# A change to a kernel

A Trainium2 kernel in raw Bass for eight cores. Each change is traced through the code before it is run; then its result is given, and at the end why.

## The inputs

From the reference program:

~~~python
kernel_name = 'mk_prb_d2_jaxref_1024_3c4736'
~~~

The reference program's inputs, by name, type and shape, before any split over the cores:

~~~text
L0_attn_x: float32 [8, 2048, 1024]
L0_attn_gamma: float32 [1024]
L0_attn_w_q: float32 [1024, 128]
L0_attn_w_kv: float32 [1024, 256]
L0_attn_w_out: float32 [128, 1024]
L0_ffn_Wr: float32 [1024, 8]
L0_ffn_br: float32 [8]
L0_ffn_W1: float32 [8, 1024, 4096]
L0_ffn_b1: float32 [8, 4096]
L0_ffn_W2: float32 [8, 4096, 1024]
L0_ffn_b2: float32 [8, 1024]
L1_attn_W_Q: float32 [32, 1024, 32]
L1_attn_W_K: float32 [32, 1024, 32]
L1_attn_W_V: float32 [2048, 1024, 1]
L1_attn_W_O: float32 [2048, 1, 1024]
L1_attn_b_Q: float32 [32, 32]
L1_attn_b_K: float32 [32, 32]
L1_attn_b_V: float32 [2048, 1]
L1_attn_virtual_k: float32 [16, 32, 32]
L1_attn_virtual_v: float32 [16, 2048, 1]
L1_ffn_W1: float32 [4096, 1024]
L1_ffn_b1: float32 [4096]
L1_ffn_W2: float32 [1024, 4096]
L1_ffn_b2: float32 [1024]
~~~

## The kernel

This version passes the check below. Parts that the changes do not touch are left out, as marked.

~~~python
import numpy as np
import ml_dtypes
from contextlib import ExitStack
import concourse.bass as bass
import concourse.mybir as mybir
from concourse.bass_utils import run_bass_kernel_spmd
F32 = mybir.dt.float32
BF16 = mybir.dt.bfloat16
I32 = mybir.dt.int32
U8 = mybir.dt.uint8
AX = mybir.AxisListType.X
OP = mybir.AluOpType
ACT = mybir.ActivationFunctionType
D = 1024
DT = 8
VKV = 16
ROT_BASE = 10000.0
EXP_SHIFT = -20.0
QSC = 0.25
L1QSC = 32.0 ** -0.5
bfdt = ml_dtypes.bfloat16
SLOTS = 128
# ... lines 23 to 29 stand in the diff
    c["ident16"] = np.eye(128, dtype=np.float32).astype(bfdt)
    c["ones_row_bf"] = np.ones((1, 128), dtype=np.float32).astype(bfdt)
    pos = np.arange(T, dtype=np.float64)
    freq = ROT_BASE ** (np.arange(16, dtype=np.float64) / 16.0)
    ang = pos[None, :] / freq[(np.arange(128) % 16)][:, None]
# ... lines 35 to 42 left out
    c["pflip"] = pf.astype(bfdt)
# ... lines 44 to 58 left out
CSHAPES = dict(ident32=(128, 128, F32), ident16=(128, 128, BF16),
               ones_row_bf=(1, 128, BF16),
               pflip=(128, 128, BF16),
# ... lines 62 to 65 left out
T = 2048
NT = T // 128
NCH = T // 512
def build():
    nc = bass.Bass("TRN2", target_bir_lowering=False)
    dt = nc.dram_tensor
    x_in = dt("x", [T, D], F32, kind="ExternalInput").ap()
# ... lines 73 to 84 left out
    wvf1 = dt("L1_WV", [D, 2048], F32, kind="ExternalInput").ap()
# ... lines 86 to 101 left out
    o_out = dt("o", [T, D], F32, kind="ExternalOutput").ap()
    xn_rows = dt("xn_rows", [T, D], BF16, kind="Internal").ap()
    xs = dt("xs", [NTILE * SLOTS, D], BF16, kind="Internal").ap()
    ys = dt("ys", [NTILE * SLOTS, D], F32, kind="Internal").ap()
    q_sc = dt("q_sc", [8, 128, T], BF16, kind="Internal").ap()
    k_sc = dt("k_sc", [8, 128, T + VKV], BF16, kind="Internal").ap()
# ... lines 108 to 114 left out
    def sbl(st, name, shape, ty, **kw):
        count[0] += 1
        return st.enter_context(nc.sbuf_tensor(f"{name}_{count[0]}", list(shape), ty, **kw))
    live_sems = []
    def sem(name):
        live_sems.append(nc.alloc_semaphore(name=name))
        return live_sems[-1]
# ... lines 122 to 126 left out
    xnT = sbl(st_xn, "xnT", (128, DT, T), BF16, side="right")
    acc = sbl(st_acc, "acc", (128, NT, D), F32, side="right")
    consts = {nm: sbl(es, "s_" + nm, (p_, f_), ty) for nm, (p_, f_, ty) in CSHAPES.items()}
# ... lines 130 to 132 left out
    gate = sbl(es, "gate", (128, NT), F32)
    slot_i = sbl(es, "slot_i", (128, NT), I32)
# ... lines 135 to 145 left out
    PS = [pA[:, 0:512], pA[:, 512:1024], pB[:, 0:512], pB[:, 512:1024],
          pC[:, 0:512], pC[:, 512:1024], pD[:, 0:512], pD[:, 512:1024]]
    PSB = [p.bitcast(BF16) for p in PS]
    ident32, ident16 = consts["ident32"], consts["ident16"]
    ones_row_bf, ones_row_f32 = consts["ones_row_bf"], consts["ones_sq_f32"][0:1, :]
    def phase_setup(d_x):
# ... lines 152 to 154 left out
        with ExitStack() as st:
# ... lines 156 to 165 left out
            with nc.Block() as block:
                @block.sync
                def _(sp):
                    for nm in CSHAPES:
                        sp.dma_start(out=consts[nm][:], in_=ci[nm]).then_inc(d_const, 16)
                    for g in range(4):
                        sp.dma_start(out=acc[:, 4 * g:4 * g + 4, :],
                                     in_=x_in.rearrange("(i p) d -> p i d", p=128)[:, 4 * g:4 * g + 4, :]
                                     ).then_inc(d_x[g], 16)
                    sp.wait_ge(d_const, 16 * len(CSHAPES))
# ... lines 176 to 190 left out
                def _(pe):
                    pe.wait_ge(d_const, 16 * len(CSHAPES))
                    pe.wait_ge(d_par, 16 * 7)
                    for k, (src, dst, p_) in enumerate(todo):
                        if k >= 2:
                            pe.wait_ge(v_ev, k - 1)
                        pe.matmul(PS[k % 2][:, 0:p_], lhsT=src, rhs=ident32[0:p_, 0:p_],
                                  start=True, stop=True).then_inc(p_tr, 1)
                @block.vector
                def _(dve):
                    for k, (src, dst, p_) in enumerate(todo):
                        dve.wait_ge(p_tr, k + 1)
                        dve.tensor_copy(dst, PS[k % 2][:, 0:p_]).then_inc(v_ev, 1)
                    dve.wait_ge(d_par, 16 * 7)
                    dve.wait_ge(v_ev, len(todo))
                    for a in range(DT):
                        dve.tensor_scalar(out=wqkv_b[:, a, 0:128], in0=wqf[:, a, 0:128],
                                          scalar1=gamma_c[:, a:a + 1], scalar2=QSC,
                                          op0=OP.mult, op1=OP.mult)
# ... lines 210 to 225 stand in the diff
            std = sbl(st, "ln_std", (128, NT), F32)
            rstd = sbl(st, "ln_rstd", (128, NT), F32)
            nmr = sbl(st, "ln_nmr", (128, NT), F32)
            s_col = sbl(st, "ln_scol", (128, NT), F32)
# ... lines 230 to 259 stand in the diff
                        act.wait_ge(v_var, g + 1)
                        act.activation(std[:, 4 * g:4 * g + 4], vare[:, 4 * g:4 * g + 4],
                                       ACT.Sqrt).then_inc(a_sd, 1)
                        act.wait_ge(v_rs, g + 1)
# ... lines 264 to 289 stand in the diff
                            dve.drain()
                            for i in range(4 * g, 4 * g + 4):
                                dve.bn_aggr(mv[:, i, :], stats[:, i % 4, :, :].rearrange("p a b -> p (a b)"))
                            dve.drain()
                            dve.tensor_scalar(out=vare[:, 4 * g:4 * g + 4], in0=mv[:, 4 * g:4 * g + 4, 1],
                                              scalar1=1e-5, scalar2=None, op0=OP.add).then_inc(v_var, 1)
                        if g >= 1:
                            for i in range(4 * g - 4, 4 * g):
                                dve.wait_ge(p_xt, i + 1)
                                dve.tensor_copy(xnT[:, :, i * 128:(i + 1) * 128],
                                                PSB[i % 4].rearrange("p (a t) -> p a t", a=DT)
                                                ).then_inc(v_xt, 1)
                        if g < 4:
                            dve.wait_ge(a_sd, g + 1)
                            dve.reciprocal(rstd[:, 4 * g:4 * g + 4], std[:, 4 * g:4 * g + 4])
                            dve.drain()
# ... lines 306 to 321 stand in the diff
                        pe.wait_ge(a_xn, i + 1)
                        if i >= 4:
                            pe.wait_ge(v_xt, i - 3)
                        for a in range(DT):
                            ins = pe.transpose(PSB[i % 4][:, a * 128:(a + 1) * 128],
                                               xnb[:, i % 4, a * 128:(a + 1) * 128], ident16[:])
                        ins.then_inc(p_xt, 1)
    def tern_src(k):
        return (w1_1 if k < 16 else w2_1)[:, (k % 16) * 2048:(k % 16 + 1) * 2048]
    def tern_dst(k):
        return (w1t_sc if k < 16 else w2t_sc)[:, (k % 16) * 2048:(k % 16 + 1) * 2048]
    def phase_l0_state(s_tok, qT, q_tok, M_b, M_c, redc):
        d_bd, v_one, d_z, v_z = sem("st_dbd"), sem("st_one"), sem("st_dz"), sem("st_vz")
        d_t, a_ab = [sem("st_dt0"), sem("st_dt1")], sem("st_aab")
        p_q, a_q, v_kv, p_st, p_tr, a_tr = (sem("st_pq"), sem("st_aq"), sem("st_vkv"), sem("st_pst"),
                                            sem("st_ptr"), sem("st_atr"))
        with ExitStack() as st:
# ... lines 339 to 342 left out
            wbuf = sbl(st, "wbuf", (128, 2, 2048), F32)
            wabs = sbl(st, "wabs", (128, 2048), BF16)
            zrow = sbl(st, "zrow", (128, D), BF16)
            with nc.Block() as block:
                @block.sync
                def _(sp):
                    sp.dma_start(out=bdmask[:], in_=bdmask_in).then_inc(d_bd, 16)
                    for k in range(TERN_A):
                        if k >= 2:
                            sp.wait_ge(a_ab, k - 1)
                        sp.dma_start(out=wbuf[:, k % 2, :], in_=tern_src(k)).then_inc(d_t[k % 2], 16)
# ... lines 354 to 361 left out
                def _(pe):
                    def project(i):
                        if i >= 2:
                            pe.wait_ge(a_q, i - 1)
                        for a in range(DT):
                            ins = pe.matmul(PS[5 + i % 2][:, 0:384], lhsT=xnT[:, a, i * 128:(i + 1) * 128],
# ... lines 368 to 395 left out
                def _(act):
                    act.wait_ge(v_one, 1)
                    for i in range(NT + 1):
                        if i < NT:
# ... lines 400 to 404 left out
                            act.activation(q_tok[:, i, :], ps[:, 0:128], ACT.Copy,
                                           scale=s_tok[:, i:i + 1]).then_inc(a_q, 1)
# ... lines 407 to 417 left out
                def _(dve):
                    dve.memset(vx[:, :, :, 16:17], 1.0).then_inc(v_one, 1)
                    dve.memset(zrow[:], 0.0).then_inc(v_z, 1)
                    for i in range(NT):
# ... lines 422 to 424 left out
                        for hf in range(2):
                            ins = dve.tensor_tensor(
# ... lines 427 to 447 left out
        d_wo, d_y, g_x = sem("o_dwo"), sem("o_dy"), sem("o_gx")
        d_t, a_ab, v_rd, p_rd = [sem("o_dt0"), sem("o_dt1")], sem("o_aab"), sem("o_vrd"), sem("o_prd")
# ... lines 450 to 464 left out
                def _(sp):
                    for k in range(TERN_A, 32):
                        j = k - TERN_A
                        if j >= 2:
                            sp.wait_ge(a_ab, j - 1)
                        sp.dma_start(out=wbuf[:, j % 2, :], in_=tern_src(k)).then_inc(d_t[j % 2], 16)
                @block.gpsimd
                def _(pool):
                    pool.dma_start(out=wo_b[:], in_=wo0).then_inc(d_wo, 16)
                    for i in range(NT):
                        pool.wait_ge(a_y, i + 1)
                        pool.tensor_tensor(out=acc[:, i, :], in0=acc[:, i, :], in1=yat[:, i % 2, :],
                                           op=OP.add).then_inc(g_x, 1)
                        pool.wait_ge(g_x, i + 1)
                        pool.dma_start(out=o_out[i * 128:(i + 1) * 128, :], in_=acc[:, i, :]).then_inc(d_y, 16)
                    pool.wait_ge(d_y, 16 * NT)
# ... lines 481 to 575 left out
    def phase_route():
        d_rc, d_xr = sem("r_dc"), sem("r_dxr")
        d_sc = [sem(f"r_dsc{j}") for j in range(4)]
        p_lg, v_df, a_ex, v_oh, p_rk, v_sl, v_tb = (sem("r_plg"), sem("r_vdf"), sem("r_aex"), sem("r_voh"),
                                                    sem("r_prk"), sem("r_vsl"), sem("r_vtb"))
        with ExitStack() as st:
# ... lines 582 to 606 left out
            with nc.Block() as block:
                @block.sync
                def _(sp):
                    for nm in RSHAPES:
                        sp.dma_start(out=rc[nm][:], in_=ci[nm]).then_inc(d_rc, 16)
                    sp.dma_start(out=xn_tok[:], in_=xn_rows.rearrange("(i p) d -> p i d", p=128)
                                 ).then_inc(d_xr, 16)
# ... lines 614 to 636 left out
                def _(act):
                    act.wait_ge(v_df, 1)
                    act.activation(ex[:], df[:], ACT.Exp).then_inc(a_ex, 1)
                @block.vector
                def _(dve):
# ... lines 642 to 694 left out
                    dve.drain()
                    dve.tensor_reduce(et[:, 1:NTILE + 1], past[:], AX, OP.add)
                    dve.drain()
                    dve.tensor_scalar(out=et[:, 1:NTILE + 1], in0=et[:, 1:NTILE + 1], scalar1=7.0, scalar2=None,
                                      op0=OP.min)
                    dve.drain()
                    dve.tensor_tensor(out=ch[:], in0=et[:, 1:NTILE + 1], in1=et[:, 0:NTILE], op=OP.not_equal)
                    dve.drain()
# ... lines 703 to 705 left out
                    dve.drain()
                    dve.tensor_tensor(out=at[:], in0=at[:], in1=ch[:], op=OP.add)
                    dve.drain()
# ... lines 709 to 711 left out
                    dve.tensor_scalar(out=etab_i[0:1, 2, :], in0=et[0:1, 1:NTILE + 1], scalar1=16384.0, scalar2=None,
                                      op0=OP.mult).then_inc(v_tb, 1)
                @block.gpsimd
                def _(pool):
                    pool.wait_ge(d_xr, 16)
                    pool.wait_ge(v_sl, 1)
                    for i in range(NT):
                        if i >= 4:
                            pool.wait_ge(d_sc[i % 4], 16 * (i // 4))
                        pool.indirect_dma_start(
                            out=xs[:, :], out_offset=bass.IndirectOffsetOnAxis(ap=slot_i[:, i:i + 1], axis=0),
                            in_=xn_tok[:, i, :], in_offset=None).then_inc(d_sc[i % 4], 16)
                    for j in range(4):
                        pool.wait_ge(d_sc[j], 16 * NT // 4)
    def turn_piece(dve, k, j, wbuf, tbuf, tlow, d_t, d_ts, v_tt):
        dve.wait_ge(d_t[j % 2], 16 * (j // 2 + 1))
        if j >= 1:
            dve.wait_ge(v_tt, j)
        dve.tensor_scalar(out=tlow[:], in0=wbuf[:, j % 2, :], scalar1=thr[:, k // 16, 1:2], scalar2=None, op0=OP.is_lt)
        if j >= 2:
            dve.wait_ge(d_ts[j % 2], 16 * (j // 2))
        dve.drain()
        dve.scalar_tensor_tensor(out=tbuf[:, j % 2, :], in0=wbuf[:, j % 2, :], scalar=thr[:, k // 16, 0:1],
                                 in1=tlow[:], op0=OP.is_gt, op1=OP.subtract).then_inc(v_tt, 1)
    def phase_moe():
        d_w1 = [sem(f"m_dw1{c}") for c in range(8)]
        d_w2 = [sem(f"m_dw2{c}") for c in range(8)]
        d_b2, d_b1, d_xs = [[sem(f"m_{n}{s}") for s in range(2)] for n in ("db2", "db1", "dxs")]
        d_y = [sem("m_dy0"), sem("m_dy1")]
        p_x, v_x, p_1, a_1, p_2, v_y = sem("m_px"), sem("m_vx"), sem("m_p1"), sem("m_a1"), sem("m_p2"), sem("m_vy")
# ... lines 742 to 748 stand in the diff
            tlow = sbl(st, "tlow", (128, 2048), BF16)
            W1b = sbl(st, "W1b", (128, 8, DT, 512), BF16)
            W2b = sbl(st, "W2b", (128, 8, 4, D), BF16)
            xr = sbl(st, "xr", (128, 2, D), BF16)
            xsT = sbl(st, "xsT", (128, 2, DT, SLOTS), BF16)
            h = sbl(st, "h", (128, NH, 4, SLOTS), BF16)
            b1t = sbl(st, "b1t", (128, 2, 32), F32)
            b2t = sbl(st, "b2t", (1, 2, D), BF16)
            yst = sbl(st, "yst", (128, 2, D), F32)
            with nc.Block() as block:
# ... lines 759 to 798 left out
                def _(sp):
                    for t in range(-1, NTILE + 1):
                        n = t + 1
                        if n < NTILE:
# ... lines 803 to 808 left out
                            with sp.register(f"b1_at{n}") as br:
                                sp.reg_load(br, etab_i[0:1, 2, n:n + 1])
                                b1_at = sp.snap(br, donate=True, min_val=0, max_val=7 * 16384, out_of_modulus=4)
                                sp.dma_start(out=b1t[:, n % 2, :], in_=b1_0[bass.ds(b1_at, 16384)].bitcast(F32)
                                             .rearrange("(p f) -> p f", p=128)).then_inc(d_b1[n % 2], 16)
                        for j in pieces(t):
                            if j >= 2:
                                sp.wait_ge(v_tt, j - 1)
                            sp.dma_start(out=wbuf[:, j % 2, :], in_=tern_src(j)).then_inc(d_t[j % 2], 16)
                            if j >= 1:
# ... lines 819 to 825 stand in the diff
                            y = t - 1
                            sp.wait_ge(v_y, 2 * (y + 1))
                            sp.dma_start(out=ys[y * SLOTS:(y + 1) * SLOTS, :], in_=yst[:, y % 2, :]
# ... lines 829 to 835 stand in the diff
                        pe.wait_ge(d_xs[t % 2], 16 * (t // 2 + 1))
                        if t >= 1:
                            pe.wait_ge(v_x, t)
                        for a in range(DT):
                            ins = pe.transpose(PSB[3][:, a * 128:(a + 1) * 128],
                                               xr[:, t % 2, a * 128:(a + 1) * 128], ident16[:])
                        ins.then_inc(p_x, 1)
                    def first(u):
# ... lines 844 to 849 left out
                        for f in range(4):
                            for a in range(DT):
                                ins = pe.matmul(PS[u % 3][:, f * SLOTS:(f + 1) * SLOTS],
                                                lhsT=W1b[:, c, a, f * 128:(f + 1) * 128],
                                                rhs=xsT[:, t % 2, a, :], start=(a == 0), stop=(a == DT - 1))
                        ins.then_inc(p_1, 1)
                    def second(w):
# ... lines 857 to 863 left out
                        for dch in range(2):
# ... lines 865 to 868 left out
                            for f in range(4):
                                ins = pe.matmul(ps, lhsT=h[:, w % NH, f, :],
                                                rhs=W2b[:, c, f, dch * 512:(dch + 1) * 512],
                                                start=False, stop=(c == 7 and f == 3))
                            ins.then_inc(p_2, 1)
# ... lines 874 to 883 left out
                def _(act):
                    for u in range(8 * NTILE):
                        t, c = u // 8, u % 8
                        if c == 0:
                            act.wait_ge(d_b1[t % 2], 16 * (t // 2 + 1))
                        if u >= NH:
                            act.wait_ge(p_2, 2 * (u - NH) + 2)
                        act.wait_ge(p_1, u + 1)
                        for f in range(4):
                            ins = act.activation(h[:, u % NH, f, :], PS[u % 3][:, f * SLOTS:(f + 1) * SLOTS],
                                                 ACT.Relu, bias=b1t[:, t % 2, 4 * c + f:4 * c + f + 1])
                        ins.then_inc(a_1, 1)
                @block.vector
                def _(dve):
                    def take(t):
                        dve.wait_ge(p_x, t + 1)
                        if t >= 2:
                            dve.wait_ge(p_1, 8 * (t - 1))
                        dve.tensor_copy(xsT[:, t % 2, :, :], PSB[3].rearrange("p (a s) -> p a s", a=DT)
                                        ).then_inc(v_x, 1)
                    take(0)
                    for t in range(NTILE + 1):
                        if t + 1 < NTILE:
                            take(t + 1)
                        for j in pieces(t):
                            turn_piece(dve, j, j, wbuf, tbuf, tlow, d_t, d_ts, v_tt)
                        if t < 1:
                            continue
                        y = t - 1
                        for k in range(2):
                            dve.wait_ge(p_2, 16 * y + 14 + k + 1)
                            if y >= 2 and k == 0:
# ... lines 916 to 933 stand in the diff
            Wk = sbl(st, "Wk", (128, DT, D), BF16)
            bqs = sbl(st, "bqs", (128, 8), F32)
# ... lines 936 to 988 stand in the diff
                            for a in range(DT):
                                ins = pe.matmul(PS[p % 4], lhsT=(Wk if which else Wq)[:, a, a2 * 128:(a2 + 1) * 128],
# ... lines 991 to 1008 stand in the diff
                        if which == 0:
                            act.activation(qb[:, p % 4, :], PS[p % 4], ACT.Identity, bias=bqs[:, a2:a2 + 1],
                                           scale=L1QSC).then_inc(a_ev, 1)
# ... lines 1012 to 1038 stand in the diff
        with nc.Block() as block:
            @block.gpsimd
            def _(pool):
                pool.wait_ge(v_one, 1)
                pool.dma_start(out=v_ext[0:VKV, NT, :, 0:64],
                               in_=vv1_in.rearrange("v (h r) -> v h r", h=32)).then_inc(d_vv, 16)
                pool.wait_ge(d_vv, 16)
            @block.sync
            def _(sp):
                for half in range(2):
                    for kvt in range(NT):
                        sp.wait_ge(a_ev, 2 * (half * NT + kvt) + 2)
                        sp.dma_start(out=v_sc[4 * half:4 * half + 4, :, kvt, :].rearrange("g p m -> p g m"),
                                     in_=v_ext[:, kvt, 16 * half:16 * half + 16, :]
                                     .rearrange("p (g h) m -> p g (h m)", g=4)).then_inc(d_vs, 16)
                sp.wait_ge(d_vv, 16)
                sp.dma_start(out=v_sc[:, :, NT, :].rearrange("g p m -> p g m"),
                             in_=v_ext[:, NT, :, :].rearrange("p (g h) m -> p g (h m)", g=8)).then_inc(d_vs, 16)
                sp.wait_ge(d_vs, 16 * (2 * NT + 1))
# ... lines 1058 to 1074 left out
            def _(dve):
                dve.memset(v_ext[:, NT, :, :], 0.0)
                dve.drain()
                dve.memset(v_ext[:, :, :, 64:65], 1.0).then_inc(v_one, 1)
            @block.scalar
            def _(act):
                act.wait_ge(v_one, 1)
                for half in range(2):
                    for kvt in range(NT):
                        for hc2 in range(2):
                            g = (half * NT + kvt) * 2 + hc2
                            hc = half * 2 + hc2
                            act.wait_ge(p_v, g + 1)
                            act.copy(v_ext[:, kvt, hc * 8:(hc + 1) * 8, 0:64],
                                     PS[4 + g % 4].rearrange("p (h r) -> p h r", h=8)).then_inc(a_ev, 1)
    def phase_l1_mix():
# ... lines 1091 to 1126 left out
        with ExitStack() as st:
# ... lines 1128 to 1143 left out
            SC = [pA, pB]
            FB = [pD[:, 0:512], pD[:, 512:1024]]
# ... lines 1146 to 1149 left out
            with nc.Block() as block:
# ... lines 1151 to 1351 left out
                def _(dve):
                    def take_values(c, pair):
# ... lines 1354 to 1364 left out
                        if pair == 15:
# ... lines 1366 to 1370 left out
                            dve.drain()
                            dve.tensor_copy(recMb[:], denM[:]).then_inc(v_rc, 1)
                    def scale_values(c, h):
                        dve.wait_ge(p_rb, 32 * c + h + 1)
                        z_ = zT[64 * (h % 2):64 * (h % 2) + 64, c % 2, h // 2, :]
                        dve.tensor_tensor(out=z_, in0=z_, in1=CB[h % 2][0:64, :], op=OP.mult).then_inc(v_zn, 1)
# ... lines 1377 to 1381 left out
                    def mask(s):
# ... lines 1383 to 1386 left out
                        for k, rows, col, q0, nq, mk in segs:
                            e_ = expT[0:rows, s % 2, :, col:col + min(nq, 128 - mk)]
                            m_ = s_mask[0:rows, mk:min(mk + nq, 128)]
                            ins = dve.tensor_tensor(
                                out=e_, in0=e_, in1=m_.rearrange("p (o n) -> p o n", o=1)
                                .broadcast_to([rows, 2, min(nq, 128 - mk)]), op=OP.mult)
                        if segs:
                            ins.then_inc(v_m, 1)
# ... lines 1395 to 1408 left out
                                scale_values(c, h)
                    for k in range(8):
                        take_out(8 * (NCH - 1) + k, LB[k])
    with es:
        d_x0 = [sem(f"d_x{j}") for j in range(4)]
# ... lines 1414 to 1420 stand in the diff
            M_c = sbl(st_l0, "M_c", (1, 136), BF16)
            redc = sbl(st_l0, "redc", (128, 34), F32)
            phase_l0_state(s_tok, qT, q_tok, M_b, M_c, redc)
            phase_l0_out(qT, q_tok, M_b, M_c, redc)
        st_acc.close()
        phase_route()
        st_xn.close()
        st_w0.close()
# ... lines 1429 to 1446 stand in the diff
        phase_l1_mix()
        st_xn2.close()
    return nc
def flat(a):
    return np.ascontiguousarray(a, dtype=np.float32).reshape(-1)
def host_inputs(inputs, T=2048):
    f32 = np.float32
    c = host_constants(T)
# ... lines 1455 to 1458 left out
    WV = np.ascontiguousarray(inputs["L1_attn_W_V"][:, :, 0].T)
# ... lines 1460 to 1502 left out
def kernel(**inputs):
    T = 2048
# ... lines 1505 to 1509 left out
~~~

## The check

Each version is built for the chip and then run in the instruction-level simulator with its race detector on. The run must end, and the outputs must be finite and agree with the reference within bounds. A version can fail by a data race, a semaphore race, a deadlock, NaN or inf, wrong values, a read of memory that it has not written, or a refusal by the build. The simulator fills memory that was never written with NaN and refuses most reads of bytes that still belong to an earlier tile. The race detector takes semaphore waits and drains, with what follows from them, as order. Queue order serves between TensorE's matmuls and transposes, except in the row-tile case below; on another engine it does not order a compute instruction's write after an earlier compute instruction's read, whatever the distance. It also counts as data races, when nothing orders them, two engines on one PSUM bank and 32-partition quadrant, reads included; two matmuls from different row tiles of one tiling mode into one bank and quadrant; and two Pool instructions in which different Q7 cores both read or both write the same 16 partitions, the cores being counted from each operand's start partition. A wait on an engine's compute instruction covers its earlier compute instructions. Most reads of SBUF or PSUM bytes last written under another tensor's name are refused, padding included.

## Change 1, to the kernel above

~~~diff
--- before.py
+++ after.py
@@ -23,7 +23,6 @@
 WBYTES = 128 * 4096 * 4
 NTILE = 2048 // SLOTS + 7
 TERN_A = 10
-TERN_M = 24
 def host_constants(T):
     c = {}
     c["ident32"] = np.eye(128, dtype=np.float32)
@@ -210,16 +209,13 @@
                         dve.tensor_scalar(out=wqkv_b[:, a, 128:384], in0=wqf[:, a, 128:384],
                                           scalar1=gamma_c[:, a:a + 1], scalar2=None, op0=OP.mult)
                     dve.tensor_copy(wr_b[:], wrtmp[:]).then_inc(v_dr, 1)
-    def phase_layernorm(tag, src, first, s_tok, d_x):
-        d_y = [sem(f"{tag}d_y{j}") for j in range(4)]
-        d_st = [sem(f"{tag}d_st{j}") for j in range(4)]
-        v_acc, v_var, a_sd, v_rs = sem(tag + "v_acc"), sem(tag + "v_var"), sem(tag + "a_sd"), sem(tag + "v_rs")
-        a_xn, p_xt, v_xt = sem(tag + "a_xn"), sem(tag + "p_xt"), sem(tag + "v_xt")
-        v_si = sem(tag + "v_si")
-        srcv = src.rearrange("(i p) d -> p i d", p=128)
+    def phase_layernorm(s_tok, d_x):
+        d_st = [sem(f"n0d_st{j}") for j in range(4)]
+        v_var, a_sd, v_rs = sem("n0v_var"), sem("n0a_sd"), sem("n0v_rs")
+        a_xn, p_xt, v_xt = sem("n0a_xn"), sem("n0p_xt"), sem("n0v_xt")
+        v_si = sem("n0v_si")
         with ExitStack() as st:
             xnb = sbl(st, "ln_xnb", (128, 4, D), BF16)
-            yg = sbl(st, "ln_yg", (128, 4, D if not first else 2), F32)
             stats = sbl(st, "ln_stats", (128, 4, 2, 6), F32)
             mv = sbl(st, "ln_mv", (128, NT, 2), F32)
             vare = sbl(st, "ln_vare", (128, NT), F32)
@@ -230,30 +226,12 @@
             with nc.Block() as block:
                 @block.sync
                 def _(sp):
-                    for g in range(0 if first else 4):
-                        sp.dma_start(out=acc[:, 4 * g:4 * g + 4, :], in_=srcv[:, 4 * g:4 * g + 4, :]
-                                     ).then_inc(d_x[g], 16)
                     for i in range(NT):
-                        if first:
-                            sp.wait_ge(a_xn, i + 1)
-                            sp.dma_start(out=xn_rows[i * 128:(i + 1) * 128, :], in_=xnb[:, i % 4, :]
-                                         ).then_inc(d_st[i % 4], 16)
-                        else:
-                            sp.wait_ge(v_acc, i + 1)
-                            sp.dma_start(out=o_out[i * 128:(i + 1) * 128, :], in_=acc[:, i, :]
-                                         ).then_inc(d_st[i % 4], 16)
+                        sp.wait_ge(a_xn, i + 1)
+                        sp.dma_start(out=xn_rows[i * 128:(i + 1) * 128, :], in_=xnb[:, i % 4, :]
+                                     ).then_inc(d_st[i % 4], 16)
                     for j in range(4):
                         sp.wait_ge(d_st[j], 16 * NT // 4)
-                if not first:
-                    @block.gpsimd
-                    def _(pool):
-                        for i in range(NT):
-                            if i >= 4:
-                                pool.wait_ge(v_acc, i - 3)
-                            pool.indirect_dma_start(
-                                out=yg[:, i % 4, :], out_offset=None, in_=ys[:, :],
-                                in_offset=bass.IndirectOffsetOnAxis(ap=slot_i[:, i:i + 1], axis=0)
-                                ).then_inc(d_y[i % 4], 16)
                 @block.scalar
                 def _(act):
                     for g in range(4):
@@ -264,26 +242,16 @@
                         for i in range(4 * g, 4 * g + 4):
                             if i >= 4:
                                 act.wait_ge(p_xt, i - 3)
-                                if first:
-                                    act.wait_ge(d_st[i % 4], 16 * (i // 4))
+                                act.wait_ge(d_st[i % 4], 16 * (i // 4))
                             act.activation(xnb[:, i % 4, :], acc[:, i, :], ACT.Identity,
                                            bias=nmr[:, i:i + 1], scale=rstd[:, i:i + 1]).then_inc(a_xn, 1)
-                    if first:
-                        act.wait_ge(v_si, 1)
-                        act.activation(s_tok[:], s_col[:], ACT.Sqrt)
+                    act.wait_ge(v_si, 1)
+                    act.activation(s_tok[:], s_col[:], ACT.Sqrt)
                 @block.vector
                 def _(dve):
                     for g in range(5):
                         if g < 4:
                             dve.wait_ge(d_x[g], 16)
-                            for i in range(4 * g, 4 * g + 4):
-                                if not first:
-                                    dve.wait_ge(d_y[i % 4], 16 * (i // 4 + 1))
-                                    dve.scalar_tensor_tensor(out=acc[:, i, :], in0=yg[:, i % 4, :],
-                                                             scalar=gate[:, i:i + 1], in1=acc[:, i, :],
-                                                             op0=OP.mult, op1=OP.add).then_inc(v_acc, 1)
-                            if not first:
-                                dve.wait_ge(v_acc, 4 * g + 4)
                             for i in range(4 * g, 4 * g + 4):
                                 for hf in range(2):
                                     dve.bn_stats(stats[:, i % 4, hf, :], acc[:, i, hf * 512:(hf + 1) * 512])
@@ -306,16 +274,15 @@
                             dve.scalar_tensor_tensor(out=nmr[:, 4 * g:4 * g + 4], in0=mv[:, 4 * g:4 * g + 4, 0],
                                                      scalar=-1.0, in1=rstd[:, 4 * g:4 * g + 4],
                                                      op0=OP.mult, op1=OP.mult).then_inc(v_rs, 1)
-                    if first:
-                        dve.wait_ge(v_var, 4)
-                        dve.reciprocal(s_col[:], vare[:])
-                        dve.drain()
-                        dve.tensor_tensor(out=s_col[:], in0=s_col[:], in1=mv[:, :, 1], op=OP.mult)
-                        dve.drain()
-                        dve.tensor_scalar(out=s_col[:], in0=s_col[:], scalar1=9.765625e-28,
-                                          scalar2=None, op0=OP.max)
-                        dve.drain()
-                        dve.reciprocal(s_col[:], s_col[:]).then_inc(v_si, 1)
+                    dve.wait_ge(v_var, 4)
+                    dve.reciprocal(s_col[:], vare[:])
+                    dve.drain()
+                    dve.tensor_tensor(out=s_col[:], in0=s_col[:], in1=mv[:, :, 1], op=OP.mult)
+                    dve.drain()
+                    dve.tensor_scalar(out=s_col[:], in0=s_col[:], scalar1=9.765625e-28,
+                                      scalar2=None, op0=OP.max)
+                    dve.drain()
+                    dve.reciprocal(s_col[:], s_col[:]).then_inc(v_si, 1)
                 @block.tensor
                 def _(pe):
                     for i in range(NT):
@@ -742,7 +709,7 @@
         d_t, d_ts, v_tt = [sem("m_dt0"), sem("m_dt1")], [sem("m_dts0"), sem("m_dts1")], sem("m_vtt")
         NH = 10
         def pieces(t):
-            return range(TERN_M * max(0, t - NTILE + 5) // 6, TERN_M * max(0, t - NTILE + 6) // 6)
+            return range(32 * max(0, t - NTILE + 6) // 7, 32 * max(0, t - NTILE + 7) // 7)
         with ExitStack() as st:
             wbuf = sbl(st, "wbuf", (128, 2, 2048), F32)
             tbuf = sbl(st, "tbuf", (128, 2, 2048), BF16)
@@ -819,7 +786,7 @@
                                 sp.wait_ge(v_tt, j)
                                 sp.dma_start(out=tern_dst(j - 1), in_=tbuf[:, (j - 1) % 2, :]
                                              ).then_inc(d_ts[(j - 1) % 2], 16)
-                            if j == TERN_M - 1:
+                            if j == 32 - 1:
                                 sp.wait_ge(v_tt, j + 1)
                                 sp.dma_start(out=tern_dst(j), in_=tbuf[:, j % 2, :]).then_inc(d_ts[j % 2], 16)
                         if t >= 1:
@@ -829,7 +796,7 @@
                                          ).then_inc(d_y[y % 2], 16)
                     for s in range(2):
                         sp.wait_ge(d_y[s], 16 * ((NTILE + 1 - s) // 2))
-                        sp.wait_ge(d_ts[s], 16 * ((TERN_M + 1 - s) // 2))
+                        sp.wait_ge(d_ts[s], 16 * ((32 + 1 - s) // 2))
                 @block.tensor
                 def _(pe):
                     def turn(t):
@@ -916,18 +883,30 @@
                                 dve.wait_ge(d_y[y % 2], 16 * (y // 2))
                             dve.tensor_copy(yst[:, y % 2, k * 512:(k + 1) * 512], PS[4 + 2 * (y % 2) + k]
                                             ).then_inc(v_y, 1)
-    def phase_l1_qk(WVb, bv_r, wbuf, tbuf, tlow):
+    def phase_l1_norm_qk(WVb, bv_r):
+        d_x, d_y, d_st = [[sem(f"k_{n}{j}") for j in range(m)] for n, m in (("dx", 4), ("dy", 4), ("dst", 4))]
+        v_acc, v_var, a_sd, v_rs = sem("k_vacc"), sem("k_vvar"), sem("k_asd"), sem("k_vrs")
+        a_xn, p_xt, a_xt = sem("k_axn"), sem("k_pxt"), sem("k_axt")
         d_sc, d_wq, d_wk, d_vk, d_qk, d_vs = (sem("k_dsc"), sem("k_dwq"), sem("k_dwk"), sem("k_dvk"),
                                             [sem(f"k_dqk{j}") for j in range(4)],
                                             sem("k_dvs"))
         d_bv, d_wv = sem("v_dbv"), [sem("v_dw0"), sem("v_dw1")]
         v_bq, p_pq, a_ev, p_fl, v_ro = sem("k_vbq"), sem("k_pq"), sem("k_ev"), sem("k_fl"), sem("k_ro")
-        d_t, d_ts, v_tt = [sem("k_dt0"), sem("k_dt1")], [sem("k_dts0"), sem("k_dts1")], sem("k_vtt")
-        NP = 32 - TERN_M
-        items = [(w_, a2_, c_) for w_ in range(2) for a2_ in range(8) for c_ in range(NCH)]
+        items = [(c_, w_, a2_) for c_ in range(NCH) for w_ in range(2) for a2_ in range(8)]
         nit = len(items)
+        outv = o_out.rearrange("(i p) d -> p i d", p=128)
+        wv_r = wvf1.rearrange("(a p) m -> p a m", p=128)
         with ExitStack() as st:
-            rotT = sbl(st, "rotT", (128, 4, T), BF16)
+            accr = sbl(st, "accr", (128, 8, D), F32)
+            yg = sbl(st, "yg", (128, 4, D), F32)
+            xnb = sbl(st, "xnb", (128, 2, D), BF16)
+            stats = sbl(st, "stats", (128, 4, 2, 6), F32)
+            mv = sbl(st, "mv", (128, NT, 2), F32)
+            vare = sbl(st, "vare", (128, NT), F32)
+            std = sbl(st, "std", (128, NT), F32)
+            rstd = sbl(st, "rstd", (128, NT), F32)
+            nmr = sbl(st, "nmr", (128, NT), F32)
+            rotT = sbl(st, "rotT", (128, 4, 4, 512), BF16)
             vkT = sbl(st, "vkT", (128, 8, VKV), BF16)
             sincos = sbl(st, "sincos", (128, 2, T), BF16)
             Wq = sbl(st, "Wq", (128, DT, D), BF16)
@@ -936,53 +915,84 @@
             qb = sbl(st, "qb", (128, 4, 512), BF16)
             rt1 = sbl(st, "rt1", (128, 2, 512), BF16)
             rt2 = sbl(st, "rt2", (128, 2, 512), BF16)
-            wv_r = wvf1.rearrange("(a p) m -> p a m", p=128)
             with nc.Block() as block:
                 @block.gpsimd
                 def _(pool):
+                    def gather(c):
+                        for i in range(4 * c, 4 * c + 4):
+                            if i >= 4:
+                                pool.wait_ge(v_acc, i - 3)
+                            pool.indirect_dma_start(
+                                out=yg[:, i % 4, :], out_offset=None, in_=ys[:, :],
+                                in_offset=bass.IndirectOffsetOnAxis(ap=slot_i[:, i:i + 1], axis=0)
+                                ).then_inc(d_y[i % 4], 16)
+                    gather(0)
                     pool.dma_start(out=Wq[:], in_=wqf1.rearrange("(a p) m -> p a m", p=128)).then_inc(d_wq, 16)
                     pool.dma_start(out=sincos[:, 0, :], in_=sin_in).then_inc(d_sc, 16)
                     pool.dma_start(out=sincos[:, 1, :], in_=cos_in).then_inc(d_sc, 16)
+                    gather(1)
                     pool.dma_start(out=Wk[:], in_=wkf1.rearrange("(a p) m -> p a m", p=128)).then_inc(d_wk, 16)
                     pool.dma_start(out=vkT[:], in_=vk1.rearrange("(a p) m -> p a m", p=128),
                                    allow_slow_non_contiguous=True).then_inc(d_vk, 16)
+                    gather(2)
                     pool.dma_start(out=bv_r[:], in_=bv1).then_inc(d_bv, 16)
-                    for half in range(2):
-                        pool.dma_start(out=WVb[:, half, :, :], in_=wv_r[:, :, half * 1024:(half + 1) * 1024]
-                                       ).then_inc(d_wv[half], 16)
+                    pool.dma_start(out=WVb[:, 0, :, :], in_=wv_r[:, :, 0:1024]).then_inc(d_wv[0], 16)
+                    gather(3)
+                    pool.dma_start(out=WVb[:, 1, :, :], in_=wv_r[:, :, 1024:2048]).then_inc(d_wv[1], 16)
                     pool.wait_ge(d_vk, 16)
                     pool.wait_ge(d_bv, 16)
                     for half in range(2):
                         pool.wait_ge(d_wv[half], 16)
                 @block.sync
                 def _(sp):
-                    for j in range(2):
-                        sp.dma_start(out=wbuf[:, j, :], in_=tern_src(TERN_M + j)).then_inc(d_t[j], 16)
-                    sp.wait_ge(d_vk, 16)
-                    sp.dma_start(out=k_sc[:, :, T:T + VKV].rearrange("g p m -> p g m"), in_=vkT[:],
-                                 allow_slow_non_contiguous=True).then_inc(d_vs, 16)
-                    for g in range(16):
-                        sp.wait_ge(v_ro, 4 * (g + 1))
-                        dst = q_sc[g, :, :] if g < 8 else k_sc[g - 8, :, 0:T]
-                        sp.dma_start(out=dst, in_=rotT[:, g % 4, :]).then_inc(d_qk[g % 4], 16)
-                        for j in range(NP):
-                            if 4 * g <= 7 * j + 6 < 4 * g + 4:
-                                sp.wait_ge(v_tt, j + 1)
-                                sp.dma_start(out=tern_dst(TERN_M + j), in_=tbuf[:, j % 2, :]
-                                             ).then_inc(d_ts[j % 2], 16)
-                                if j + 2 < NP:
-                                    sp.dma_start(out=wbuf[:, j % 2, :], in_=tern_src(TERN_M + j + 2)
-                                                 ).then_inc(d_t[j % 2], 16)
-                    for j in range(2):
-                        sp.wait_ge(d_ts[j], 16 * ((NP + 1 - j) // 2))
+                    def load_rows(c):
+                        for j in range(4 if c >= 2 else 0):
+                            sp.wait_ge(d_st[j], 16 * (c - 1))
+                        if c >= 2:
+                            sp.wait_ge(a_xn, 4 * (c - 1))
+                        sp.dma_start(out=accr[:, 4 * (c % 2):4 * (c % 2) + 4, :], in_=outv[:, 4 * c:4 * c + 4, :]
+                                     ).then_inc(d_x[c], 16)
+                    load_rows(0)
+                    load_rows(1)
+                    for c in range(NCH + 1):
+                        if c < NCH:
+                            for i in range(4 * c, 4 * c + 4):
+                                sp.wait_ge(v_acc, i + 1)
+                                sp.dma_start(out=o_out[i * 128:(i + 1) * 128, :], in_=accr[:, i % 8, :]
+                                             ).then_inc(d_st[i % 4], 16)
+                        if c == 0:
+                            sp.wait_ge(d_vk, 16)
+                            sp.dma_start(out=k_sc[:, :, T:T + VKV].rearrange("g p m -> p g m"), in_=vkT[:],
+                                         allow_slow_non_contiguous=True).then_inc(d_vs, 16)
+                        for g in range(4 * c - 4, 4 * c) if c >= 1 else ():
+                            sp.wait_ge(v_ro, 4 * (g + 1))
+                            dst = (q_sc if g % 4 < 2 else k_sc)[4 * (g % 2):4 * (g % 2) + 4, :,
+                                                                (c - 1) * 512:c * 512]
+                            sp.dma_start(out=dst.rearrange("g p m -> p g m"), in_=rotT[:, g % 4, :, :]
+                                         ).then_inc(d_qk[g % 4], 16)
+                        if c + 2 < NCH:
+                            load_rows(c + 2)
                     for j in range(4):
                         sp.wait_ge(d_qk[j], 16 * 4)
+                        sp.wait_ge(d_st[j], 16 * NT // 4)
                     sp.wait_ge(d_vs, 16)
                 @block.tensor
                 def _(pe):
+                    def turn(i):
+                        pe.wait_ge(a_xn, i + 1)
+                        if i >= 1:
+                            pe.wait_ge(a_xt, i)
+                        for a in range(DT):
+                            ins = pe.transpose(PSB[7][:, a * 128:(a + 1) * 128],
+                                               xnb[:, i % 2, a * 128:(a + 1) * 128], ident16[:])
+                        ins.then_inc(p_xt, 1)
+                    for i in range(4):
+                        turn(i)
                     for p in range(nit + 2):
                         if p < nit:
-                            which, a2, c = items[p]
+                            c, which, a2 = items[p]
+                            if p % 16 == 0:
+                                pe.wait_ge(a_xt, 4 * (c + 1))
                             pe.wait_ge(d_wk if which else d_wq, 16)
                             if p >= 4:
                                 pe.wait_ge(a_ev, p - 3)
@@ -991,18 +1001,41 @@
                                                 rhs=xnT[:, a, c * 512:(c + 1) * 512],
                                                 start=(a == 0), stop=(a == DT - 1))
                             ins.then_inc(p_pq, 1)
+                            if c + 1 < NCH and 11 <= p % 16 < 15:
+                                turn(4 * (c + 1) + p % 16 - 11)
                         if p >= 2:
                             f = p - 2
                             pe.wait_ge(a_ev, f + 1)
-                            if f >= 4:
-                                pe.wait_ge(v_ro, f - 3)
-                            pe.matmul(PS[4 + f % 4], lhsT=consts["pflip"][:], rhs=qb[:, f % 4, :],
+                            if f >= 3:
+                                pe.wait_ge(v_ro, f - 2)
+                            pe.matmul(PS[4 + f % 3], lhsT=consts["pflip"][:], rhs=qb[:, f % 4, :],
                                       start=True, stop=True).then_inc(p_fl, 1)
                 @block.scalar
                 def _(act):
+                    def root(c):
+                        act.wait_ge(v_var, c + 1)
+                        act.activation(std[:, 4 * c:4 * c + 4], vare[:, 4 * c:4 * c + 4], ACT.Sqrt).then_inc(a_sd, 1)
+                    def normalise(i):
+                        act.wait_ge(v_rs, i // 4 + 1)
+                        if i >= 2:
+                            act.wait_ge(p_xt, i - 1)
+                        act.activation(xnb[:, i % 2, :], accr[:, i % 8, :], ACT.Identity,
+                                       bias=nmr[:, i:i + 1], scale=rstd[:, i:i + 1]).then_inc(a_xn, 1)
+                    def take(i):
+                        act.wait_ge(p_xt, i + 1)
+                        act.copy(xnT[:, :, i * 128:(i + 1) * 128], PSB[7].rearrange("p (a t) -> p a t", a=DT)
+                                 ).then_inc(a_xt, 1)
+                    root(0)
+                    normalise(0)
+                    normalise(1)
+                    for i in range(4):
+                        take(i)
+                        if i + 2 < 4:
+                            normalise(i + 2)
                     act.wait_ge(v_bq, 1)
                     for p in range(nit):
-                        which, a2, c = items[p]
+                        c, which, a2 = items[p]
+                        k = p % 16
                         act.wait_ge(p_pq, p + 1)
                         if p >= 4:
                             act.wait_ge(v_ro, p - 3)
@@ -1012,27 +1045,75 @@
                         else:
                             act.activation(qb[:, p % 4, :], PS[p % 4], ACT.Identity,
                                            bias=bk_c[:, a2:a2 + 1]).then_inc(a_ev, 1)
+                        if c + 1 < NCH:
+                            n = 4 * (c + 1)
+                            if k == 5:
+                                root(c + 1)
+                            if k in (9, 10):
+                                normalise(n + k - 9)
+                            if k >= 12:
+                                take(n + k - 12)
+                            if k in (12, 13):
+                                normalise(n + k - 10)
                 @block.vector
                 def _(dve):
+                    def combine(i):
+                        dve.wait_ge(d_x[i // 4], 16)
+                        dve.wait_ge(d_y[i % 4], 16 * (i // 4 + 1))
+                        dve.scalar_tensor_tensor(out=accr[:, i % 8, :], in0=yg[:, i % 4, :], scalar=gate[:, i:i + 1],
+                                                 in1=accr[:, i % 8, :], op0=OP.mult, op1=OP.add).then_inc(v_acc, 1)
+                    def measure(i):
+                        dve.wait_ge(v_acc, i + 1)
+                        for hf in range(2):
+                            dve.bn_stats(stats[:, i % 4, hf, :], accr[:, i % 8, hf * 512:(hf + 1) * 512])
+                    def spread(c):
+                        dve.drain()
+                        for i in range(4 * c, 4 * c + 4):
+                            dve.bn_aggr(mv[:, i, :], stats[:, i % 4, :, :].rearrange("p a b -> p (a b)"))
+                        dve.drain()
+                        dve.tensor_scalar(out=vare[:, 4 * c:4 * c + 4], in0=mv[:, 4 * c:4 * c + 4, 1],
+                                          scalar1=1e-5, scalar2=None, op0=OP.add).then_inc(v_var, 1)
+                    def invert(c):
+                        dve.wait_ge(a_sd, c + 1)
+                        dve.reciprocal(rstd[:, 4 * c:4 * c + 4], std[:, 4 * c:4 * c + 4])
+                        dve.drain()
+                        dve.scalar_tensor_tensor(out=nmr[:, 4 * c:4 * c + 4], in0=mv[:, 4 * c:4 * c + 4, 0],
+                                                 scalar=-1.0, in1=rstd[:, 4 * c:4 * c + 4],
+                                                 op0=OP.mult, op1=OP.mult).then_inc(v_rs, 1)
                     dve.tensor_scalar(out=bqs[:], in0=bq_c[:], scalar1=L1QSC, scalar2=None,
                                       op0=OP.mult).then_inc(v_bq, 1)
-                    dve.wait_ge(d_sc, 32)
+                    for i in range(4):
+                        combine(i)
+                        measure(i)
+                    spread(0)
+                    invert(0)
                     for p in range(nit):
-                        which, a2, c = items[p]
-                        g = 8 * which + a2
+                        c, which, a2 = items[p]
+                        k = p % 16
+                        grp = p // 4
                         dve.wait_ge(a_ev, p + 1)
+                        if p == 0:
+                            dve.wait_ge(d_sc, 32)
                         dve.tensor_tensor(out=rt1[:, p % 2, :], in0=qb[:, p % 4, :],
                                           in1=sincos[:, 1, c * 512:(c + 1) * 512], op=OP.mult)
                         dve.wait_ge(p_fl, p + 1)
-                        dve.tensor_tensor(out=rt2[:, p % 2, :], in0=PS[4 + p % 4],
+                        dve.tensor_tensor(out=rt2[:, p % 2, :], in0=PS[4 + p % 3],
                                           in1=sincos[:, 0, c * 512:(c + 1) * 512], op=OP.mult)
-                        if c == 0 and g >= 4:
-                            dve.wait_ge(d_qk[g % 4], 16 * (g // 4))
+                        if p % 4 == 0 and grp >= 4:
+                            dve.wait_ge(d_qk[grp % 4], 16 * (grp // 4))
                         dve.drain()
-                        dve.tensor_tensor(out=rotT[:, g % 4, c * 512:(c + 1) * 512], in0=rt1[:, p % 2, :],
+                        dve.tensor_tensor(out=rotT[:, grp % 4, p % 4, :], in0=rt1[:, p % 2, :],
                                           in1=rt2[:, p % 2, :], op=OP.add).then_inc(v_ro, 1)
-                        if p % 7 == 6 and p // 7 < NP:
-                            turn_piece(dve, TERN_M + p // 7, p // 7, wbuf, tbuf, tlow, d_t, d_ts, v_tt)
+                        if c + 1 < NCH:
+                            n = 4 * (c + 1)
+                            if k < 4:
+                                combine(n + k)
+                            if 1 <= k < 5:
+                                measure(n + k - 1)
+                            if k == 4:
+                                spread(c + 1)
+                            if k == 6:
+                                invert(c + 1)
     def phase_l1_v(WVb, bv_r, v_ext):
         d_vv, d_vs = sem("v_dvv"), sem("v_dvs")
         v_one, p_v, a_ev = sem("v_one"), sem("v_p"), sem("v_ev")
@@ -1414,7 +1495,7 @@
         phase_setup(d_x0)
         with ExitStack() as st_l0:
             s_tok = sbl(st_l0, "s_tok", (128, NT), F32)
-            phase_layernorm("n0", x_in, True, s_tok, d_x0)
+            phase_layernorm(s_tok, d_x0)
             q_tok = sbl(st_l0, "q_tok", (128, NT, 128), BF16)
             qT = sbl(st_l0, "qT", (128, T), BF16)
             M_b = sbl(st_l0, "M_b", (128, 2312), BF16)
@@ -1429,18 +1510,12 @@
         recycle_sems()
         phase_moe()
         recycle_sems()
-        st_acc2, st_xn2 = ExitStack(), ExitStack()
+        st_xn2 = ExitStack()
         xnT = sbl(st_xn2, "xnT", (128, DT, T), BF16, side="right")
-        acc = sbl(st_acc2, "acc", (128, NT, D), F32, side="right")
-        phase_layernorm("n1", o_out, False, None, [sem(f"n1d_x{j}") for j in range(4)])
-        st_acc2.close()
         with ExitStack() as st_l1:
             WVb = sbl(st_l1, "WVb", (128, 2, DT, 1024), BF16)
             bv_r = sbl(st_l1, "bv_r", (1, 2048), BF16)
-            wbuf = sbl(st_l1, "wbuf", (128, 2, 2048), F32)
-            tbuf = sbl(st_l1, "tbuf", (128, 2, 2048), BF16)
-            tlow = sbl(st_l1, "tlow", (128, 2048), BF16)
-            phase_l1_qk(WVb, bv_r, wbuf, tbuf, tlow)
+            phase_l1_norm_qk(WVb, bv_r)
             v_ext = sbl(st_l1, "v_ext", (128, NT + 1, 32, 65), BF16)
             phase_l1_v(WVb, bv_r, v_ext)
         recycle_sems()
~~~

### Trace

1. The diff, in order.
   - `TERN_M` goes.
   - `phase_layernorm` keeps only its `first` branch; `yg`, `d_y`, `v_acc` and the gather go with the other branch.
   - MoE `pieces` spans 32 pieces over seven trips, with end counts to match.
   - `phase_l1_qk` becomes `phase_l1_norm_qk`. Gather, combine, statistics, normalise and transpose are interleaved with projection and rotation by column block c. New buffers are `accr`, `yg`, two-slot `xnb`, the statistics tiles and a reshaped `rotT`. Flips use banks 4 to 6, transposes bank 7.
   - The second 64 KiB `acc` and the ternary buffers of layer 1 go.

2. `phase_layernorm`. `d_x[g]` is raised in `phase_setup`. The stores wait on `a_xn`, and ACT still waits `p_xt` and `d_st[i % 4]` at 16*(i//4) before reusing `xnb`. `v_si` still orders `s_col` into the root. The removed waits served only the removed gather and combine.

3. `pieces`, with NTILE = 23. At t=16 it is range(0,0), at t=17 0..3, at t=20 `32*3//7`=13 to 17, at t=23 27..31. The ranges abut and cover 0 to 31. SP stores j-1 after loading j, and 31 after `v_tt` 32. The final wait is (33-s)//2 = 16 stores per parity, which matches. Can SP and DVE lock across trips? Both do pieces(t) and then y=t-1. Piece j needs store j-2, issued in SP's step j-1. There is no cycle.

4. Space in the new phase. Inner tiles: `accr` 32768, `yg` 16384, `xnb` 4096, statistics 192+128+256, `rotT` 16384, `vkT` 256, `sincos` 8192, `Wq` and `Wk` 32768, `bqs` 32, `qb` 4096, `rt1` and `rt2` 4096: 119648 bytes. Adding `WVb` 32768, `bv_r` 4096 and `xnT` 32768 gives 189280. The MoE phase, under the same persistent tiles, holds 16384+8192+4096+65536+65536+4096+4096+10240+256+4096+8192 = 190720. The new phase is 1440 bytes smaller than one that fits, so space closes.

5. Loads into `accr`. `load_rows(2)` overwrites slots 0..3. It waits each `d_st[j]` at 16 and `a_xn` at 4. Those cover the stores and the normalises of tiles 0..3; `bn_stats` reads precede `v_rs`, through the drain in `spread(0)`, and ACT waits `v_rs` before `a_xn`. `load_rows(3)` waits 32 and 8, the same for tiles 4..7. Could a partial sum on `d_st` meet a wait? Iteration 1 stores only after `load_rows(2)` saw 16, and iteration 2 only after 32. Groups 2 and 3 may overlap, but the only later wait is the full 64. In DRAM, storing group c waits on `v_acc`, which follows `d_x[c]`, so each row is read before it is rewritten.

6. Gather. Tile i waits `v_acc` at i-3, meaning combine(i-4) is complete. That combine also waited the previous `d_y[i % 4]`, so there is one gather in flight per semaphore. DVE waits 16*(i//4+1): 16, 32, 48, 64, as it should be.

7. DVE statistics. `measure(i)` waits `v_acc` i+1 after the in-place combine. `spread` drains before and after `bn_aggr`, so measure(4) overwriting `stats` slot 0 follows the second drain of spread(0). At c=0, combines 4..7 run at k=0..3, measures at k=1..4, `spread(1)` at k=4 after measure(7), and invert(1) at k=6. `rstd` is drained before `nmr`. The `rt1`/`rt2` slots of item p-2 are separated from their rewrite at p by item p-1's drain.

8. Startup of ACT and PE. normalise(0) and (1), then take(0) on `p_xt` 1. turn(1) needs `a_xt` 1. normalise(2) needs `p_xt` 1 and normalise(3) needs 2. Turns 2 and 3 follow. `a_xn` reaches 4 and `a_xt` 4, which releases item 0.

9. Does the interleaving deadlock at c=0? ACT root(1) at p=5 needs `v_var` 2, given by DVE after item 4. Item 4 needs `p_fl` 5, and PE does flip 4 in trip 6. Before that PE needs only `a_ev` 5, already given before root. DVE invert(1) at p=6 then waits for `a_sd` 2 without a ring. ACT p=9 needs `v_rs` 2, which follows item 6; `p_fl` 7 comes from PE trip 8, whose waits are `a_ev` 5 and 7 and `v_ro` 4. It is available.

10. PE p=11 runs turn(4), needing `a_xn` 5 from ACT p=9. PE p=12 raises `p_pq` 13 before turn(5), which needs `a_xt` 5 from take(4) at ACT p=12. That trip needs `v_ro` 9, item 8, flip 8 in PE trip 10. turn(6) needs normalise(6) at ACT p=12 and take(5) at p=13, after `p_pq` 14 is already raised. turn(7) needs normalise(7) at ACT p=13 and take(6) at p=14. At p=16 PE needs `a_xt` 8 from take(7) at ACT p=15, which needs `p_pq` 16 and `v_ro` 12, flip 11 of PE trip 13. Progress holds; later blocks repeat it and the last adds no turns.

11. SP against DVE. DVE p=16 needs `d_qk[0]` 16. SP in c=1 first waits `v_acc` 5..8, met by p=3, then stores g=0 at `v_ro` 4. load_rows(3) needs `a_xn` 8, met at ACT p=13. Combine(8) at p=16 needs load_rows(2), issued in SP's c=0 trip. Combine(12) at p=32 needs load_rows(3), issued in c=1. DVE p=48 needs `d_qk[0]` 48 from g=8. SP's wait on `d_vk` follows gather(1), which needs only `v_acc` 4. All satisfiable.

12. PSUM. Flip f uses bank 4 + f%3 and waits `v_ro` f-2, so item f-3 has been read; DVE reads `PS[4 + p % 3]`. Bank 7 is rewritten only after `a_xt` i. Projections keep four banks, guarded by `a_ev` p-3. The bf16 transpose fills 8*128*2 = 2048 bytes, one bank, with aligned even runs, which the Trainium skill's "PSUM — Partial Sum Buffer" page describes as landing in place. ACT reads it as bf16, which is allowed.

13. Is the output indexing right? Group g holds four a2 blocks of block c-1: g%4 = 0, 1 are q heads 0..3 and 4..7, and 2, 3 are k. `4*(g%2)` and columns (c-1)*512 agree, and both sides are (128, 4, 512). A `rotT` slot is reused after `d_qk[grp % 4]` at 16*(grp//4), and each semaphore ends at 64. `qb` reuse waits `v_ro` p-3, which also covers the flip through `p_fl`.

14. First readers. `xnT` columns are written by take under the new name before PE's wait at p%16 == 0. `sincos` is awaited at 32 once. `xnb` slot reuse waits `p_xt` i-1. `WVb` and `bv_r` are awaited by Pool at block end. `acc` is no longer touched in layer 1.

15. No fault was found. The riskiest new access is the reload of `accr` over rows still used by stores, ACT and DVE; `d_st[j]` at 16*(c-1) with `a_xn` at 4*(c-1) closes it. Some risk remains in the tight cross-engine interleaving, but the forecast is a pass.

Verdict before the run: it passes the check (chance of passing: 88 in 100).

### Result

The version passed the check. It also gave the right result on a Trainium2 chip.

## Why change 1 passed

A near version deadlocked:

~~~text
DeadlockException: Deadlock detected!
simulate(): machine quiescent with 5 timeline(s) still parked — deadlock:
  Core 0: DVE waits for PE, PE waits for ACT, ACT waits for DVE.
  Core 0: DVE is stuck at I-15020 (EventSemaphore, just before kernel.py:1100): k_fl (Sem134) is 6 and must be >= 7. PE I-13800 (Matmult, kernel.py:1011) would add 1, but comes 12 instructions after I-13788, where PE is stuck; 57 more instructions would add to it.
[cut]
~~~

From that version to this one:

~~~diff
--- before.py
+++ after.py
@@ -1002,6 +1002,6 @@
                                                 start=(a == 0), stop=(a == DT - 1))
                             ins.then_inc(p_pq, 1)
-                            if c + 1 < NCH and p % 16 in (8, 10, 12, 14):
-                                turn(4 * (c + 1) + (p % 16 - 8) // 2)
+                            if c + 1 < NCH and 11 <= p % 16 < 15:
+                                turn(4 * (c + 1) + p % 16 - 11)
                         if p >= 2:
                             f = p - 2
@@ -1050,10 +1050,10 @@
                             if k == 5:
                                 root(c + 1)
-                            if k in (6, 7):
-                                normalise(n + k - 6)
-                            if k in (9, 11, 13, 15):
-                                take(n + (k - 9) // 2)
-                            if k in (9, 11):
-                                normalise(n + 2 + (k - 9) // 2)
+                            if k in (9, 10):
+                                normalise(n + k - 9)
+                            if k >= 12:
+                                take(n + k - 12)
+                            if k in (12, 13):
+                                normalise(n + k - 10)
                 @block.vector
                 def _(dve):
~~~

The riskiest place is the three-engine interleave, where each next block's normalise and transposes sit among the projections. At block 0, ACT's `normalise(4)` waits `v_rs` at 2. DVE gives it in `invert(1)`, after item 6 has passed `dve.wait_ge(p_fl, p + 1)` at 7. Flip 6 is issued in PE trip 8. PE runs its queue in order, so nothing waiting on `normalise(4)` may stand before that flip.

The near version broke this. It ran `turn(4)` in trip 8, before the flip of that trip. The turn waited `a_xn` at 5, from ACT's `normalise(4)`, which waited `v_rs` at 2. DVE was stuck one step earlier. The message shows `k_fl` at 6, needing 7, and the matmult that would add 1 lies 12 instructions after PE's stuck one. That is the distance from the wait on `a_xn`, past the wait on `a_xt`, 8 transposes and two flip waits, to the flip. PE's wait on `a_xn` is inferred from this count, since the message does not name it.

Now `if c + 1 < NCH and 11 <= p % 16 < 15:` puts `turn(4)` in trip 11, after flips 6, 7 and 8 are issued. ACT normalises tiles 4 and 5 at k = 9 and 10, and tiles 6 and 7 at k = 12 and 13. `take(4)` at ACT p=12 needs `v_ro` 9, which needs flip 8 from trip 10, and `turn(5)` in trip 12 follows `p_pq` 13. The rule is code-derived: no engine's in-order queue may close a ring of waits.

The trace in hindsight. Steps 9 and 10 decided it: they place flip 6 in trip 8, ahead of the first turn, and follow the turns to trip 16. Step 9 has two incomplete wait lists. "PE needs only `a_ev` 5" is false: trip 6's flip 4 also waits `v_ro` at 2, and its projection waits `d_wq` at 16 and `a_ev` at 3. "whose waits are `a_ev` 5 and 7 and `v_ro` 4" omits `d_wk` at 16, since p=8 has `which` 1. Step 8 likewise leaves out that item 0 also waits `d_wq` at 16. All of these can be met, so the conclusion stands. Step 13 misnames the blocks as "q heads 0..3 and 4..7": they are 128-row blocks of `q_sc`, and with `L1QSC = 32.0 ** -0.5` for a head width of 32 each block holds four heads; the indexing it checks is right. The passed check settles the left-out parts for the simulator, and the chip run gave the right result.

To carry over. When work for a later block is interleaved into several in-order engine queues, place each wait after every instruction on that queue that its producer's chain needs, and trace one full block with numbers.
